# A change to a kernel

A Trainium2 kernel in raw Bass. Each change is traced through the code before it is run; then its result is given, and at the end why.

## The inputs

From the reference program:

~~~python
kernel_name = 'mk_prb_d1_jaxref_r4_b799e8'
~~~

The reference program's inputs, by name, type and shape:

~~~text
L0_attn_x: float32 [16, 1024, 256]
L0_attn_Wq: float32 [256, 256]
L0_attn_bq: float32 [256]
L0_attn_Wk: float32 [256, 256]
L0_attn_bk: float32 [256]
L0_attn_Wv: float32 [256, 256]
L0_attn_bv: float32 [256]
L0_attn_Wo: float32 [256, 256]
L0_attn_bo: float32 [256]
L0_attn_token_positions: int32 [512]
L0_ffn_W_fc: float32 [1024, 256]
L0_ffn_W_proj: float32 [256, 1024]
~~~

## The kernel

This version passes the check below. Parts that the changes do not touch are left out, as marked.

~~~python
from contextlib import ExitStack
import numpy as np
import concourse.bass as bass
from concourse import mybir
F32, F32R, BF16, I32 = mybir.dt.float32, mybir.dt.float32r, mybir.dt.bfloat16, mybir.dt.int32
ALU, ACT, AX = mybir.AluOpType, mybir.ActivationFunctionType, mybir.AxisListType
P = 128
B, S, D = 16, 1024, 256
H, DK, F = 16, 16, 1024
NF = DK // 2
THETA, LN_EPS, SCALE = 10000.0, 1e-5, 1.0 / DK ** 0.5
BETA, THRESHOLD, STEPS = 0.9, 1.0, 5
# ... lines 13 to 20 left out
MASKED = -1e30
BOUND_HALF = 131 / 256
HEADROOM = 60.0 / SCALE
GAP_LIMIT = (64.0 / SCALE + HEADROOM) / (BOUND_HALF + 0.5)
# ... lines 25 to 37 left out
CARRIED = 2
# ... lines 39 to 70 left out
VALUES_AT = {(0, 0): (0, 0), (0, 3): (0, 1), (0, 4): (1, 0), (1, 0): (1, 1), (1, 3): (2, 0), (1, 4): (2, 1)}
VALUES_BARE = {(0, 0): (0, 0), (0, 3): (0, 1), (1, 3): (2, 0), (1, 4): (2, 1)}
TAKE_V_AT = {(0, 3): (0,), (1, 0): (1,), (1, 4): (2, 3)}
TAKE_V_BARE = {(0, 3): (0, 1), (1, 4): (2, 3)}
# ... lines 75 to 98 left out
Y_CARRIED_AT = (1, 0)
# ... lines 100 to 144 left out
def layer_kernel(nc, x, wqk, bqk, wv, bv, wfc, wproj, wo, bo, tables, consts, selectors, out):
    edges = spike_thresholds()
    with ExitStack() as ctx:
# ... lines 148 to 208 left out
        q_max, k_max, k_max1, k_low, gap, gap_all = (
            sb(n, [NG * H, 1]) for n in ("q_max", "k_max", "k_max1", "k_low", "gap", "gap_all"))
        flag = sb("flag", [1, 1], I32)
# ... lines 212 to 247 left out
        norm_ps, bound_step, shift_used, gap_done, gap_max, flag_done = (
            sem(n) for n in ("norm_ps", "bound_step", "shift_used", "gap_done", "gap_max", "flag_done"))
# ... lines 250 to 284 left out
        def _(sp):
# ... lines 286 to 384 left out
            def interval(b, att, last, more, norm, final=False, again=False, x_at=None):
                nb = b + 1
                d, nd = (b - B, nb - B) if again else (b, nb)
                for n in range(NSTEP):
                    if att and n == 0:
# ... lines 390 to 394 left out
                    if att and n == 1:
# ... lines 396 to 398 left out
                    if att and n == 5:
# ... lines 400 to 404 left out
                    if att and n == 8:
# ... lines 406 to 411 left out
                    if att and n == 10:
                        gather(b, 1, last)
                        load_ring(b, d, 3, b * 2 * NUNIT + 4 * NU)
                    if att and n == 12:
# ... lines 416 to 418 left out
                    if more and n == 12:
                        load_rs(nb, nd, 0, att, again)
                    if final and n == 13:
                        load_back()
                    if att and n == 14:
                        gather(b, 2, last)
                    if more and n == 14:
# ... lines 426 to 428 left out
                        if not att:
                            sp.wait_ge(cleared, 4)
                        load_ring(nb, nd, 0, b * 2 * NUNIT + 6 * NU if att else None)
# ... lines 432 to 453 left out
            alone(sp, flag_done, 1)
            loose = sp.value_load(flag[0:1, 0:1], min_val=0, max_val=1)
# ... lines 456 to 464 left out
        def _(pool):
# ... lines 466 to 502 left out
            def widest_gap():
                alone(pool, gap_done, B)
                pool.partition_all_reduce(gap_all[:, :], gap[:, :], NG * H, bass.bass_isa.ReduceOp.max
# ... lines 506 to 517 left out
            def interval(b, att, last, more, norm, first=False, final=False, again=False):
# ... lines 519 to 521 left out
                for at in ((n, place) for n in range(NSTEP) for place in range(PLACES)):
# ... lines 523 to 527 left out
                    if att and place == 1 and diagonals(2 * n):
                        mask(b, 2 * n)
                    if att and place == 4 and diagonals(2 * n + 1):
                        mask(b, 2 * n + 1)
                    if more and at in SUM_QK_AT:
                        sum_qk(nb, SUM_QK_AT[at])
                    for i in expanded.get(at, ()) if more or final else ():
                        h_low(item, i)
                    if att and at == BIAS_HERE_AT:
                        for a in range(2):
                            add_bias(b, 1, a, again)
                    if more and at == BIAS_NEXT_AT:
                        if first:
                            pool.wait_ge(bias_done, 1)
                        for a in range(2):
                            add_bias(nb, 0, a, again)
            root(0)
            low_weight(2)
            interval(-1, False, False, True, True, first=True)
            interval(0, True, False, True, True)
            with nc.Fori(1, B - 2, engines=bass.OrderedEngineSet([pool.engine]), hint_back_edge=True) as b:
                interval(b, True, True, True, True)
            interval(B - 2, True, True, True, True)
            interval(B - 1, True, True, False, False, final=True)
            widest_gap()
            alone(pool, flag_done, 1)
            loose = pool.value_load(flag[0:1, 0:1], min_val=0, max_val=1)
            with pool.If(loose > 0):
                with pool.Fori(B, 2 * B) as b:
                    alone(pool, round_done, b - B + 1)
                    root(b + 1)
                    interval(b - 1, False, False, True, False, again=True)
                    interval(b, True, False, False, False, again=True)
        @block.scalar
        def _(act):
            def high_xT(tb, n):
                g, k = n // 2, n % 2
                act.wait_ge(xT_ps, tb * 4 + n + 1)
                act.activation(xT_hi[:, k, g * G:(g + 1) * G], xT_bank[n], ACT.Copy).then_inc(xT_hi_done, 1)
            def plane_qk(nb, u):
                act.wait_ge(rot_sum, nb * 4 + u + 1)
                if u >= 2:
                    act.wait_ge(planes_out[u % 2], (nb * 2 + 1) * 2 * 16)
                act.activation(planes[u % 2][:, :, :], rot[u % 2][:, :, :], ACT.Copy).then_inc(plane_hi, 1)
            def square_qk(nb, u, tb):
                act.wait_ge(rot_sum, nb * 4 + u + 1)
                if u == 0:
                    act.wait_ge(xT_ps, tb * 4 + 4)
                act.activation(squares[:, u, :, :], rot[u % 2][:, :, :], ACT.Square).then_inc(sq_done, 1)
            def take_v(b, n):
                act.wait_ge(v_ps, b * 4 + n + 1)
                act.activation(v_sb[:, 2 * n:2 * n + 2, :, 0:DK], v_bank[n].rearrange(
                    "p (t h d) -> p t h d", t=2, d=DK), ACT.Copy).then_inc(v_copied, 1)
            def rectify(nb, item, i):
                if i == 0:
                    act.wait_ge(plane_lo, nb * 4 + 3)
                    act.wait_ge(sq_done, nb * 4 + 3)
                elif i == 1:
                    act.wait_ge(planes_out[0], (nb * 2 + 2) * 2 * 16)
                elif i == 2:
                    act.wait_ge(plane_lo, nb * 4 + 4)
                    act.wait_ge(sq_done, nb * 4 + 4)
                elif i == 3:
                    act.wait_ge(planes_out[1], (nb * 2 + 2) * 2 * 16)
                else:
                    act.wait_ge(proj_done, item + i - HB + 1)
                act.wait_ge(fc_ps, item + i + 1)
                act.activation(h_sq[i % HB][:, :], fc_bank[i % 2], ACT.Relu).then_inc(relu_done, 1)
            def weigh(b, n, pr, last):
                before = BEFORE[n]
                if pr == 0 and (last or before >= 0):
                    act.wait_ge(pv_done, (b + before // NUNIT) * NSEG + WEIGHED_BY[before % NUNIT])
                m = 2 * n + pr
                act.wait_ge(scores_ps, b * 2 * NUNIT + m + 1)
                act.activation(probs[BUFFER[n]][:, 2 * pr:2 * pr + 2, :], pair[m % NSLOT][:, :, :],
                               ACT.Exp, scale=SCALE).then_inc(exp_done, 1)
            def high_weight(n):
                hi, whole = ((wqk_hi, wqk_in), (wv_hi, wv_in), (wfc_hi, wfc_in), (wproj_hi, wproj_in))[n]
                act.wait_ge(w_in[n], 16)
                act.activation(hi[:, :, :], whole[:, :, :], ACT.Copy).then_inc(w_hi[n], 1)
            def interval(b, att, last, more, norm, first=False, final=False, again=False):
                nb = b + 1
                tb = nb + again
                item = first_item(b, first, final, again)
                expanded = relu_of(first, final)
                take_v_at = TAKE_V_AT if last else TAKE_V_BARE
                for at in ((n, place) for n in range(NSTEP) for place in range(PLACES)):
                    n, place = at
                    if att and place != 2:
                        weigh(b, 2 * n + place // 3, place % 3, last)
                    for m in take_v_at.get(at, ()) if att else ():
                        take_v(b, m)
                    for m in T_AT.get(n, ()) if place == 2 and (more or final) else ():
                        high_xT(tb, m)
                    if more and at in PLANE_AT:
                        plane_qk(nb, PLANE_AT[at])
                    if more and at in SQUARE_AT:
                        square_qk(nb, SQUARE_AT[at], tb)
                    for i in expanded.get(at, ()) if more or final else ():
                        rectify(nb, item, i)
                    if first and at == (4, 4):
                        high_weight(3)
                    if first and at == (9, 4):
                        high_weight(1)
            high_weight(0)
            high_weight(2)
            interval(-1, False, False, True, True, first=True)
            act.wait_ge(w_lo[3], 1)
            act.wait_ge(consts_done, 2)
            act.wait_ge(bias_ps, 1)
            interval(0, True, False, True, True)
            with nc.Fori(1, B - 2, engines=bass.OrderedEngineSet([act.engine]), hint_back_edge=True) as b:
                interval(b, True, True, True, True)
            interval(B - 2, True, True, True, True)
            interval(B - 1, True, True, False, False, final=True)
            alone(act, flag_done, 1)
            loose = act.value_load(flag[0:1, 0:1], min_val=0, max_val=1)
            with act.If(loose > 0):
                with act.Fori(B, 2 * B) as b:
                    alone(act, round_done, b - B + 1)
                    interval(b - 1, False, False, True, False, again=True)
                    interval(b, True, False, False, False, again=True)
        @block.vector
        def _(dve):
            def low_weight(n):
                hi, lo, whole = ((wqk_hi, wqk_lo, wqk_in), (wv_hi, wv_lo, wv_in))[n]
                dve.wait_ge(w_hi[n], 1)
                dve.tensor_tensor(lo[:, :, :], whole[:, :, :], hi[:, :, :].bitcast(F32), ALU.subtract).then_inc(w_lo[n], 1)
            def small_constants():
                dve.wait_ge(consts_in, 16 * 3)
                dve.tensor_copy(sel[:, :], sel_in[:, :]
                                ).then_inc(consts_done, 1)
                dve.tensor_scalar(neg_bqk[:, :], bqk_sb[:, :], -1.0, None, ALU.mult).then_inc(consts_done, 1)
                dve.memset(gap[:, :], 0.0).then_inc(gap_clear, 1)
            def replicate_bias():
                dve.wait_ge(bias_in, 16 * 2)
                for k in range(KD):
                    dve.tensor_scalar(bv_rep[:, k, :], ident, 0.0, bv_sb[:, k:k + 1], ALU.mult, ALU.add
                                      ).then_inc(bias_rep, 1)
            def whole_bias():
                dve.wait_ge(bias_ps, 1)
                dve.tensor_tensor(bo_sb[:, :], bo_sb[:, :], bias_bank, ALU.add).then_inc(bias_done, 1)
            def statistics(xb, t):
                if t == 0:
                    dve.wait_ge(x_in, xb * 16 + 16)
                dve.bn_stats(stats[:, t, :], xn[:, t, :]).then_inc(stats_done, 1)
            def variance(xb):
                base = xb * 6
                dve.wait_ge(stats_done, xb * NT + NT)
                dve.tensor_tensor(mean_gap[:, :], stats[:, :, 1], stats[:, :, 4], ALU.subtract).then_inc(vec_step, 1)
                dve.tensor_tensor(mean[:, :], stats[:, :, 1], stats[:, :, 4], ALU.add).then_inc(vec_step, 1)
                dve.tensor_tensor(var[:, :], stats[:, :, 2], stats[:, :, 5], ALU.add).then_inc(vec_step, 1)
                dve.wait_ge(vec_step, base + 3)
                dve.tensor_tensor(mean_gap[:, :], mean_gap[:, :], mean_gap[:, :], ALU.mult).then_inc(vec_step, 1)
                dve.tensor_scalar(mean[:, :], mean[:, :], 0.5, None, ALU.mult).then_inc(vec_step, 1)
                dve.tensor_scalar(var[:, :], var[:, :], 1.0 / D, LN_EPS, ALU.mult, ALU.add).then_inc(vec_step, 1)
                dve.wait_ge(vec_step, base + 6)
                dve.scalar_tensor_tensor(var[:, :], mean_gap[:, :], 0.25, var[:, :], ALU.mult, ALU.add
                                         ).then_inc(var_done, 1)
            def normalise(xb, t):
                dve.wait_ge(rstd_done, xb + 1)
                dve.tensor_scalar(xn[:, t, :], xn[:, t, :], mean[:, t:t + 1], rstd[:, t:t + 1],
                                  ALU.subtract, ALU.mult).then_inc(xn_done, 1)
            def low_xT(tb, n):
                g, k = n // 2, n % 2
                cols = slice(g * G, (g + 1) * G)
                dve.wait_ge(xT_hi_done, tb * 4 + n + 1)
                dve.tensor_tensor(xT_lo[:, k, cols], xT_bank[n], xT_hi[:, k, cols].bitcast(F32),
                                  ALU.subtract).then_inc(xT_lo_done, 1)
            def rotate(nb, u, eo, used):
                g, is_k = u // 2, u % 2
                cos, sin = (table[:, n, g * G:(g + 1) * G] for n in range(2))
                part, part_b = rot[u % 2], rot_b[u % 2]
                bias = bqk_sb[:, 2 * is_k + eo:2 * is_k + eo + 1]
                neg_bias = neg_bqk[:, 2 * is_k + 1:2 * is_k + 2]
                bank = qk_bank[eo]
                dve.wait_ge(qk_ps, nb * 8 + 2 * u + eo + 1)
                if eo == 0:
                    if u < 2 and used is not None:
                        dve.wait_ge(proj_done, used)
                    if u >= 2:
                        dve.wait_ge(plane_lo, nb * 4 + u - 1)
                        dve.wait_ge(sq_done, nb * 4 + u - 1)
                    dve.scalar_tensor_tensor(part[:, 0, :], bank, bias, cos, ALU.add, ALU.mult)
                    dve.scalar_tensor_tensor(part[:, 1, :], bank, bias, sin, ALU.add, ALU.mult).then_inc(rot_even, 1)
                else:
                    if u >= 2:
                        dve.wait_ge(planes_out[u % 2], (nb * 2 + 1) * 2 * 16)
                    dve.scalar_tensor_tensor(part_b[:, 0, :], bank, neg_bias, sin, ALU.subtract, ALU.mult, reverse0=True)
                    dve.scalar_tensor_tensor(part_b[:, 1, :], bank, bias, cos, ALU.add, ALU.mult).then_inc(rot_done, 1)
            def low_qk(nb, u):
                dve.wait_ge(plane_hi, nb * 4 + u + 1)
                dve.tensor_tensor(rot_b[u % 2][:, :, :].bitcast(F32R), rot[u % 2][:, :, :], planes[u % 2][:, :, :].bitcast(F32), ALU.subtract
                                  ).then_inc(plane_lo, 1)
            def invert(b, k):
                dve.wait_ge(denom_in, (b * NQUAD + 2 * k + 2) * 16)
                dve.reciprocal(denom[:, :], denom[:, :]).then_inc(recip_done, 1)
            def divide(b, k):
                dve.wait_ge(numer_in[k], (b + 1) * 2 * 4 * 16)
                dve.wait_ge(recip_in, (b * KD + k + 1) * 16)
                dve.tensor_tensor(attn[:, k, :], attn[:, k, :], recip_rows[:, :], ALU.mult).then_inc(attn_done, 1)
            def finish(b, n, banks=o_bank):
                dve.wait_ge(fin_in[n], b * 16 + 16)
                dve.wait_ge(wo_ps, b * 4 + n + 1)
                dve.tensor_tensor(fin[n][:, :, :], banks[n].rearrange("p (t d) -> p t d", d=D), fin[n][:, :, :], ALU.add
                                  ).then_inc(out_done, 1)
            def bound(nb, bank):
                STEPS_HERE = 5
                base = nb * STEPS_HERE
                dve.wait_ge(norm_ps, nb + 1)
                dve.tensor_reduce(bound_max[0:96, :], bank[0:96, :], AX.X, ALU.max).then_inc(bound_step, 1)
                dve.wait_ge(bound_step, base + 1)
                for part, to in ((0, q_max), (1, k_max), (2, k_max1)):
                    dve.tensor_copy(to[:, :], bound_max[32 * part:32 * part + 32, :]).then_inc(bound_step, 1)
                dve.wait_ge(bound_step, base + 4)
                dve.tensor_tensor(k_max[:, :], k_max[:, :], k_max1[:, :], ALU.max).then_inc(bound_step, 1)
                dve.wait_ge(bound_step, base + 5)
                dve.tensor_scalar(k_low[:, :], k_max[:, :], -HEADROOM / BOUND_HALF, None, ALU.add).then_inc(low_done, 1)
                dve.wait_ge(gap_clear, 1)
                dve.wait_ge(gap_done, nb)
                dve.scalar_tensor_tensor(gap[:, :], q_max[:, :], k_max[:, 0:1], gap[:, :], ALU.add, ALU.max
                                         ).then_inc(gap_done, 1)
                dve.wait_ge(low_done, nb + 1)
                dve.tensor_scalar(shift[:, :], bank[0:32, :], k_low[:, 0:1], -BOUND_HALF, ALU.add, ALU.mult
# ... lines 752 to 758 stand in the diff
                dve.memset(row_max[:, :, :], 0.0).then_inc(max_step, 1)
                for m in range(NMAX):
                    h, qt = m // NT, m % NT
                    col = qt // (NT // NG) * H + (h % 2) * NTILE + h // 2
                    dve.wait_ge(max_ps, d * (NMAX + 1) + m + 1)
                    dve.tensor_tensor(flat[:, qt * P:(qt + 1) * P], flat[:, qt * P:(qt + 1) * P], causal, ALU.add
                                      ).then_inc(max_step, 1)
                    dve.wait_ge(max_step, d * (NMAX + 1) + m + 2)
                    dve.tensor_reduce(row_max[:, qt, col:col + 1], flat[:, 0:(qt + 1) * P], AX.X, ALU.max
                                      ).then_inc(max_done, 1)
                dve.wait_ge(max_ps, d * (NMAX + 1) + NMAX + 1)
                dve.tensor_tensor(shift[:, :], shift[:, :].bitcast(F32), pair[0][0:NG * H, 0, :], ALU.subtract
                                  ).then_inc(exact_done, 1)
            def activate_h(item, i):
                dve.wait_ge(relu_done, item + i + 1)
                sq, hi = h_sq[i % HB][:, :], h_hi[i % HB][:, :]
                dve.tensor_tensor(sq, sq, sq, ALU.mult).then_inc(sq_h, 1)
                dve.wait_ge(sq_h, item + i + 1)
                dve.tensor_copy(hi, sq).then_inc(h_hi_done, 1)
            def spikes(half, added, a, s, biased=None):
                base = (half * 2 + a) * STEPS
                y = y_sb[:, a, :]
                if s == 0:
                    dve.wait_ge(y_copied, half * 2 + a + 1)
                    dve.wait_ge(acc_done, added)
                    dve.tensor_scalar(count[:, :], y, edges[s], None, ALU.is_gt).then_inc(spike_step, 1)
                elif s < STEPS:
                    dve.wait_ge(spike_step, base + s)
                    dve.scalar_tensor_tensor(count[:, :], y, edges[s], count[:, :], ALU.is_gt, ALU.add
                                             ).then_inc(spike_step, 1)
                else:
                    if biased is None:
                        dve.wait_ge(rs_in[a], (B * 2 + 1) * 16)
                    else:
                        dve.wait_ge(rs_biased, biased)
                    dve.wait_ge(spike_step, base + STEPS)
                    dve.scalar_tensor_tensor(
                        rs[a][:, :, :], count[:, :].rearrange("p (t d) -> p t d", d=D), 1.0 / STEPS,
                        rs[a][:, :, :], ALU.mult, ALU.add).then_inc(acc_done, 1)
            def take_y(items, group):
                dve.wait_ge(proj_done, items)
                dve.tensor_copy(y_sb[:, group % 2, :], proj_bank).then_inc(y_copied, 1)
            def take_numer(b, quad, g, last):
                dve.wait_ge(pv_done, b * NSEG + GROUP_END[quad, g])
                if g == 0 and quad % 2 == 0 and (last or quad):
                    dve.wait_ge(numer_in[0 if quad else 1], (b * 2 + quad) * 4 * 16)
                    dve.wait_ge(denom_in, (b * NQUAD + quad) * 16)
                dve.tensor_copy(numer[quad % 2][:, g * G:(g + 1) * G], pv_bank).then_inc(numer_done, 1)
            def interval(b, att, last, more, norm, first=False, final=False, again=False, bare=False):
                nb = b + 1
                tb = nb + again
                item = first_item(b, first, final, again)
                expanded, y_at = relu_of(first, final), y_of(first, final)
                for at in ((n, place) for n in range(NSTEP) for place in range(PLACES)):
                    n, place = at
                    if last and at == Y_CARRIED_AT:
                        take_y(items_before(b, again), NTG - 1)
                    if (more or final) and at in y_at:
                        take_y(item + (y_at[at] + 1) * ITEMS_OF_GROUP, y_at[at])
                    if last and at == (0, 2):
                        take_numer(b - 1, *NUMER_AT[n], last)
                    if att and n and place == 2 and n in NUMER_AT:
                        take_numer(b, *NUMER_AT[n], last)
                    if last and at == INVERT_LAST:
                        invert(b - 1, 1)
                    if last and at == DIVIDE_LAST:
                        divide(b - 1, 1)
                    for m in T_AT.get(n, ()) if place == 2 and (more or final) else ():
                        low_xT(tb, m)
                    if more and at in ROTATE_AT:
                        if first and ROTATE_AT[at] == 0:
                            dve.wait_ge(table_in, 16)
                            dve.wait_ge(consts_done, 2)
                        for eo in range(2):
                            rotate(nb, ROTATE_AT[at], eo, items_before(b, again) if att else None)
                    if last and place == 2 and n in O_AT:
                        finish(b - 1, O_AT[n])
                    if more and at in LOW_QK_AT:
                        low_qk(nb, LOW_QK_AT[at])
                    if more and at == (NORM_AT, 2):
                        bound(nb, first_norm_bank if first else norm_bank)
                        if first:
                            replicate_bias()
                    for i in expanded.get(at, ()) if more or final else ():
                        activate_h(item, i)
                    if att and at == INVERT_AT:
                        invert(b, 0)
                    if att and at == DIVIDE_AT:
                        divide(b, 0)
                    if att and at in SPIKES_HERE:
                        a, s = SPIKES_HERE[at]
                        added, biased = (b * 2 + 1 + again) * 2 + a, b * 4 + 2 + a + 1
                        if not bare:
                            spikes(halves_before(b, again) - 1, added, a, s, biased)
                        elif s == STEPS:
                            alone(dve, rs_biased, biased)
                            dve.sem_inc(acc_done, 1)
                    if final and at in SPIKES_FINAL:
                        a = SPIKES_FINAL[at]
                        for s in range(STEPS + 1):
                            spikes(half_of(b, 1, first, final, again), B * 4 + a, a, s)
                    if more and at in SPIKES_NEXT:
                        a, s = SPIKES_NEXT[at]
                        spikes(half_of(b, 0, first, final, again), (nb * 2 + again) * 2 + a, a, s, nb * 4 + a + 1)
                    if norm:
                        for t in STATS_AT.get(at, ()):
                            statistics(nb + 1, t)
                        if at == VAR_AT:
                            variance(nb + 1)
                        for t in (XN_FIRST if first else XN_AT).get(at, ()):
                            normalise(nb + 1, t)
                    if first and at == (12, 4):
                        whole_bias()
                        low_weight(1)
            def last_output(b):
                take_numer(b, *NUMER_AT[0], True)
                invert(b, 1)
                divide(b, 1)
                for n in range(4):
                    finish(b, n, end_bank)
            dve.memset(q_ring[:, :, :, :].bitcast(F32), 0.0).then_inc(cleared, 1)
            dve.memset(pv_bank, 0.0).then_inc(cleared, 1)
            for t in range(NT):
                statistics(0, t)
            variance(0)
            small_constants()
            low_weight(0)
            for t in range(NT):
                normalise(0, t)
            interval(-1, False, False, True, True, first=True)
            interval(0, True, False, True, True, bare=True)
            with nc.Fori(1, B - 2, engines=bass.OrderedEngineSet([dve.engine]), hint_back_edge=True) as b:
                interval(b, True, True, True, True)
            interval(B - 2, True, True, True, True)
            interval(B - 1, True, True, False, False, final=True)
            last_output(B - 1)
            raise_flag()
            alone(dve, flag_done, 1)
            loose = dve.value_load(flag[0:1, 0:1], min_val=0, max_val=1)
# ... lines 898 to 910 left out
        def _(pe):
# ... lines 912 to 917 left out
            def transpose(b, tb, n, att, again):
                g, k = n // KD, n % KD
                pe.wait_ge(xn_done, tb * NT + 4 * g + 4)
                if n == 0 and att:
                    pe.wait_ge(y_copied, halves_before(b, again) * 2)
                elif n < 3 and att:
# ... lines 924 to 1008 left out
            def values_and_contract(b, m, turn, again):
                item, i = items_before(b, again) - NFC, NFC - CARRIED + m
# ... lines 1011 to 1055 left out
            def output(b, n):
                if n == 0:
                    pe.wait_ge(attn_done, (b + 1) * KD)
                    pe.wait_ge(xT_lo_done, (b + 2) * 4 + 4)
                else:
                    pe.wait_ge(out_done, b * 4 + n)
                multiply_out(o_bank[n], b, n)
            def norms(nb, bank):
                pe.wait_ge(rot_done, nb * 4 + 4)
                pe.wait_ge(sq_done, nb * 4 + 4)
                for rows, w, u, first, end in (
                        (0, by_one[0], 0, True, False), (32, by_one_twice, 1, True, True), (64, by_one[1], 3, True, True),
                        (0, by_one[1], 2, False, True)):
                    for eo in range(2):
                        ins = pe.matmul(bank[rows:rows + 32, :], w, squares[:, u, eo, :], start=first and eo == 0,
                                        stop=end and eo == 1, skip_group_check=True)
                ins.then_inc(norm_ps, 1)
            def exact(nb, d):
                flat = pair[0][:, :, :].rearrange("p a q -> p (a q)")
                for m in range(NMAX):
                    h, qt = m // NT, m % NT
                    quad, tile, rows = h // 4, h // 2 % 2, slice(64 * (h % 2), 64 * (h % 2) + 64)
                    slot = quad % 2
                    if m == 0:
                        pe.wait_ge(ring_in[0], (nb * 2 + 1) * RING_DMAS * 16)
                    else:
                        pe.wait_ge(max_done, d * NMAX + m)
                    if m and m % QMAX == 0:
                        pe.wait_ge(exact_ring[slot], (d * 2 + (quad + 1) // 2) * RING_DMAS * 16)
                    for g in range(qt * P // G + 1):
                        w = min(G, (qt + 1) * P - g * G)
                        ins = pe.matmul(flat[:, g * G:g * G + w], q_ring[rows, slot, tile, qt * P:(qt + 1) * P],
                                        k_ring[rows, slot, tile, g * G:g * G + w], start=True, stop=True)
                    ins.then_inc(max_ps, 1)
                pe.wait_ge(max_done, (d + 1) * NMAX)
                for t in range(NT // NG):
                    for g in range(NG):
                        ins = pe.matmul(pair[0][0:NG * H, 0, t * P:(t + 1) * P], row_max[:, g * (NT // NG) + t, :], ident,
                                        start=g == 0, stop=g == NG - 1)
                ins.then_inc(max_ps, 1)
                alone(pe, exact_ring[0], (d + 1) * 2 * RING_DMAS * 16)
            def scores(b, n, pr, last, bounded):
                quad = n // NU
                slot = quad % 2
                if n % NU == 0 and pr == 0:
                    pe.wait_ge(ring_in[slot], (b * 2 + quad // 2 + 1) * RING_DMAS * 16)
                m = 2 * n + pr
                if m >= NSLOT or last:
                    pe.wait_ge(exp_done, b * 2 * NUNIT + m - NSLOT + 1)
                if bounded and m == NORM_PAIR:
                    pe.wait_ge(shift_used, b + 2)
                for seg, (kt, g) in enumerate(UNITS[n % NU]):
                    to, q0 = column(n, seg), first_query(kt, g)
                    for half in range(2):
                        rows = slice(64 * half, 64 * half + 64)
                        ins = pe.matmul(pair[m % NSLOT][:, half, to:to + width(kt, g)],
                                        k_ring[rows, slot, pr, kt * P:(kt + 1) * P],
                                        q_ring[rows, slot, pr, q0:(g + 1) * G], start=True, stop=True)
                ins.then_inc(scores_ps, 1)
            def weigh(b, place, last):
                n, seg = WEIGHED[place]
                quad, (kt, g) = n // NU, UNITS[n % NU][seg]
                at, q0, end = column(n, seg), first_query(kt, g), GROUP_END[quad, g]
                pe.wait_ge(exp_done, b * 2 * NUNIT + 2 * n + 2)
                if diagonals(n):
                    pe.wait_ge(mask_done, b * NMASK + MASKS_BEFORE[n + 1])
                if quad == 0:
                    pe.wait_ge(v_copied, b * 4 + kt // 2 + 1)
                if place in GROUP_START and (place or last):
                    pe.wait_ge(numer_done, b * NQUAD * NG + quad * NG + g)
                for i in range(4):
                    ins = pe.matmul(pv_bank[32 * i:32 * i + VW, q0 - g * G:G], v_sb[:, kt, 4 * quad + i, :],
                                    probs[BUFFER[n]][:, i, at:at + width(kt, g)], start=place in GROUP_START,
                                    stop=place + 1 == end, skip_group_check=True)
                ins.then_inc(pv_done, 1)
            def run(b, segments, last):
                for x in segments:
                    weigh(b, WEIGHED.index(x), last)
            def interval(b, att, last, more, norm, first=False, final=False, again=False):
                nb = b + 1
                tb = nb + again
                item = first_item(b, first, final, again)
                turns = mlp_of(first, final)
                values_at = VALUES_AT if last else VALUES_BARE
                for at in ((n, place) for n in range(NSTEP) for place in range(PLACES)):
                    n, place = at
                    if att and place != 2:
                        scores(b, 2 * n + place // 3, place % 3, last, more)
                    if last and at == (0, 2):
                        run(b - 1, LAST_RUN, last)
                    if att and place == 2 and n in RUN_AT:
                        run(b, RUN_AT[n], last)
                    if more and at == (NORM_AT, 2):
                        if att:
                            pe.wait_ge(exp_done, b * 2 * NUNIT + NORM_PAIR - NSLOT + 1)
                        norms(nb, first_norm_bank if first else norm_bank)
                    for m in T_AT.get(n, ()) if place == 2 and (more or final) else ():
                        transpose(b, tb, m, att, again)
                    if last and place == 2 and n in O_AT:
                        output(b - 1, O_AT[n])
                    if att and at in values_at:
                        m, turn = values_at[at]
                        if last and m < CARRIED:
                            values_and_contract(b, m, turn, again)
                        else:
                            values_together(b, m, turn, again)
                    if more and at in QK_AT:
                        u, turn = QK_AT[at]
                        if first and (u, turn) == (0, 0):
                            pe.wait_ge(w_lo[0], 1)
                        query_key(nb, u, turn, tb)
                    for t in turns.get(at, ()) if more or final else ():
                        mlp_turn(b, nb, item, t, last, first, final, again)
                    if first and at == (12, 4):
                        pe.wait_ge(wo_in, 16)
                        pe.wait_ge(bias_rep, KD)
                        split_product(bias_bank, [(bv_rep[:, k, :], wo_sb[:, k, :]) for k in range(KD)]
                                      ).then_inc(bias_ps, 1)
            def last_output(b):
                run(b, LAST_RUN, True)
                pe.wait_ge(attn_done, (b + 1) * KD)
                for n in range(4):
                    multiply_out(end_bank[n], b, n)
            pe.wait_ge(consts_in, 16 * 3)
            interval(-1, False, False, True, True, first=True)
            pe.wait_ge(bias_done, 1)
            pe.wait_ge(shift_used, 1)
            pe.wait_ge(w_lo[1], 1)
            pe.wait_ge(cleared, 4)
            interval(0, True, False, True, True)
            with nc.Fori(1, B - 2, engines=bass.OrderedEngineSet([pe.engine]), hint_back_edge=True) as b:
                interval(b, True, True, True, True)
            interval(B - 2, True, True, True, True)
            interval(B - 1, True, True, False, False, final=True)
            last_output(B - 1)
            alone(pe, flag_done, 1)
            loose = pe.value_load(flag[0:1, 0:1], min_val=0, max_val=1)
            with pe.If(loose > 0):
                with pe.Fori(B, 2 * B) as b:
                    alone(pe, round_done, b - B + 1)
                    interval(b - 1, False, False, True, False, again=True)
                    exact(b, b - B)
                    interval(b, True, False, False, False, again=True)
                    last_output(b)
def rotary_tables():
    inv_freq = (np.float32(1.0) / np.float32(THETA) ** (np.arange(0, DK, 2, dtype=np.float32) / np.float32(DK))).astype(np.float32)
    angles = np.arange(S, dtype=np.float32)[None, :] * inv_freq[:, None]
    rows = np.tile(np.repeat(np.arange(NF), NTILE), 2)
    return np.stack([np.cos(angles), np.sin(angles)]).astype(np.float32)[:, rows, :]
def fixed_masks():
    i = np.arange(P)
    ident = (i[:, None] == i[None, :]).astype(np.float32)
    causal = np.where(i[None, :] <= i[:, None], 0.0, MASKED).astype(np.float32)
    head = i // 64 * NTILE + i % NTILE
    mine = (head[:, None] == np.arange(H)[None, :]).astype(np.float32)
    zero = np.zeros_like(mine)
    sel = [zero, mine, zero, mine, mine]
    return np.concatenate([ident, causal], axis=1), np.concatenate(sel, axis=1)
def kernel(**inputs):
    import concourse.bacc as _bacc
    from concourse.bass_utils import run_bass_kernel_spmd as _run
    a = {n.split("_", 1)[1]: np.ascontiguousarray(inputs[n]) for n in inputs}
    half, freq, tile = (v.ravel() for v in np.meshgrid(np.arange(2), np.arange(NF), np.arange(NTILE), indexing="ij"))
    column = (2 * tile + half) * DK + 2 * freq
    order = [column, column + 1]
    laid = {
        "x": a["attn_x"],
        "wqk": np.concatenate([a[w][o].T for w in ("attn_Wq", "attn_Wk") for o in order], axis=1),
        "bqk": np.stack([a[v][o] for v in ("attn_bq", "attn_bk") for o in order], axis=1),
        "wv": a["attn_Wv"].T,
        "bv": a["attn_bv"].reshape(KD, P).T,
        "wfc": a["ffn_W_fc"].T,
        "wproj": a["ffn_W_proj"].T,
        "wo": a["attn_Wo"].T,
        "bo": a["attn_bo"],
        "tables": rotary_tables(),
        "consts": fixed_masks()[0],
        "selectors": fixed_masks()[1],
    }
    nc = _bacc.Bacc("TRN2", target_bir_lowering=False, num_devices=1, dynamic_dma_scratch_size=1024)
    arrays, args = {}, []
    for name, v in laid.items():
        v = np.ascontiguousarray(v)
        arrays[f"in_{name}"] = v
        args.append(nc.dram_tensor(f"in_{name}", v.shape, mybir.dt.from_np(v.dtype), kind="ExternalInput").ap())
    args.append(nc.dram_tensor("out", (B, S, D), F32, kind="ExternalOutput").ap())
# ... lines 1242 to 1244 left out
~~~

## The check

Each version is built for the chip and then run in the instruction-level simulator with its race detector on. The run must end, and the outputs must be finite and agree with the reference within bounds. A version can fail by a data race, a semaphore race, a deadlock, NaN or inf, wrong values, a read of memory that it has not written, or a refusal by the build. The simulator fills memory that was never written with NaN and refuses most reads of bytes that still belong to an earlier tile.

## Change 1, to the kernel above

~~~diff
--- before.py
+++ after.py
@@ -752,7 +752,7 @@
                                   ).then_inc(shift_used, 1)
             def raise_flag():
                 dve.wait_ge(gap_max, 1)
-                dve.tensor_scalar(flag[:, :], gap_all[0:1, :], GAP_LIMIT, None, ALU.is_gt).then_inc(flag_done, 1)
+                dve.tensor_scalar(flag[:, :], gap_all[0:1, :], -1.0e30, None, ALU.is_gt).then_inc(flag_done, 1)
             def exact(nb, d):
                 flat = pair[0][:, :, :].rearrange("p a q -> p (a q)")
                 alone(dve, shift_out, (nb + 1) * NG * 16)
~~~

### Trace

1. The diff has one hunk. In `raise_flag`, the immediate of the compare on `gap_all[0:1, :]` goes from `GAP_LIMIT` to `-1.0e30`. The output is still `flag` ([1,1], I32), with the increment on `flag_done`. No shape, bank, index or semaphore count is edited.

2. Is the instruction legal and its data written? `-1.0e30` lies inside fp32 range, and the Trainium skill says in its Vector operand page that an immediate is fp32. `gap_all` is written by `partition_all_reduce`, and `dve.wait_ge(gap_max, 1)` stands before the read. `gap` starts from a memset of 0.0 and is folded with `ALU.max`, so it is at least 0. Hence `0 > -1e30` gives 1, always. `value_load(..., max_val=1)` accepts it.

3. The effect is on control: `loose > 0` is now true on every engine printed. After the normal pass, `Fori(B, 2 * B)` runs 16 rounds, b = 16..31. The normal outputs are rewritten by the exact path, so that path must be sound.

4. Does `max_step` line up? DVE `exact` gives 1 for the memset plus one per m, NMAX+1 per round. The wait is `d * (NMAX + 1) + m + 2`: at d=0, m=0 it is 2 (memset and first add); at m=NMAX-1 it is NMAX+1, the round's total. At d=15 the base is 15(NMAX+1). It closes.

5. Does `max_ps`/`max_done` lock? PE raises `max_ps` NMAX times and once more for the closing product. DVE waits for `d*(NMAX+1)+m+1`, then `d*(NMAX+1)+NMAX+1`. PE waits for `max_done` at `d*NMAX+m` before overwriting `flat`, and DVE raises it on the reduce. PE m=0, DVE m=0, PE m=1 alternate; neither is ahead of its producer. The closing product waits for `(d + 1) * NMAX`, so `pair[0]` is no longer being read.

6. Could the exact ring loads be counted wrongly? For quad 1 PE asks slot 1 for (2d+1) loads, for quad 2 slot 0 for (2d+1), for quad 3 slot 1 for (2d+2). The last `alone` asks slot 0 for 2(d+1). Each slot thus has two loads a round, consistent. The issuing SP lines are left out.

7. Are the PSUM accesses of `exact` legal? `flat` spans 1024 columns, but each matmul is at most G wide and starts at a multiple of G. Row halves alternate by h, yet each m waits for the DVE reduce of the previous m, which follows that PE result. No two row tiles meet in a bank.

8. Do the spike counts continue past B? Normal batches give 4 increments of `acc_done` each (the bare interval adds its two by `sem_inc`), 64 in all; the final interval waits for 64+a and leaves 66. In round b=16 the NEXT spikes have nb=16: `(16*2+1)*2+a` = 66+a. The HERE spikes have `(16*2+1+1)*2+a` = 68+a. Round 17 begins at 70. The series is unbroken up to b=31.

9. Does normalisation continue? The prologue makes item 0, the first interval item 1, and interval B-2 makes item B. The final interval transposes tb=16. A round's `tb = nb + again` is 17 at nb=16, and the pool calls `root(b + 1)` = 17. The matching DVE call lies in lines left out.

10. Does `bound` collide with the pool's read of `gap`? Its rewrite at nb=16 waits for `gap_done` 16, which holds, and DVE has already waited for `gap_max`, after the pool's reduce. Its `bound_step` base is nb*5 = 80 after 16 earlier calls, so it matches. `low_done` nb+1 = 17 matches too.

11. Do scores use stale slots? With last False, the first NSLOT pairs skip `exp_done`. PE has waited for `round_done` and then for the final `exact_ring[0]`. Previous pairs were consumed before the output products of `last_output`, which needed them. Whether that ring reload follows `exact_done` rests on left-out SP lines. Likewise `weigh` skips `numer_done` at place 0, and the preceding round's `last_output` needs `attn_done`, which depends on those copies.

12. Could the values differ? The exact path subtracts the row maximum instead of the bound; softmax is unchanged by such a shift. `exact` seeds `row_max` with 0 only for columns then summed, and `causal` masks the diagonal block.

13. The forecast leans towards a clean run. The edit only turns on a path whose printed counts continue without a gap. The riskiest new access is the DVE read of `flat` against the PE rewrite, closed by `pe.wait_ge(max_done, d * NMAX + m)`. What remains is the left-out SP and DVE round code, where a race could sit.

Verdict before the run: it passes the check (chance of passing: 77 in 100).

### Result

The version deadlocked.

~~~text
DeadlockException: Deadlock detected!
simulate(): machine quiescent with 21 timeline(s) still parked — deadlock:
  Core 0: DVE waits for an instruction of its own.
  The program has branches, so an instruction said to be still to come may never run.
  Core 0: DVE is stuck at I-7378 (RegisterAlu, just before kernel.py:784): y_copied (Sem182) is 67 and must be >= 68. DVE I-6406 (TensorCopy, kernel.py:800) adds 1 on each pass of its loop, and DVE is stuck in that loop at I-7378; 2 more instructions would add to it.
  Core 0: ACT is stuck at I-4671 (RegisterAlu, just before kernel.py:602): pv_done (Sem193) is 796 and must be >= 797. PE I-16272 (Matmult, kernel.py:1127) adds 1 on each pass of its loop, and PE is stuck in that loop at I-16716; 47 more instructions would add to it.
  Core 0: PE is stuck at I-16716 (Matmult, kernel.py:1127): numer_done (Sem194) is 132 and must be >= 133. DVE I-7325 (TensorCopy, kernel.py:806) adds 1 on each pass of its loop, and DVE is stuck in that loop at I-7378; 7 more instructions would add to it.
  Core 0: SP is stuck at I-1624 (EventSemaphore, just before kernel.py:365): recip_done (Sem19
~~~

## Trying a fix

DVE stands before line 784 with `y_copied` at 67, needing 68. The passes before the rounds give 64. In round b=16, `interval(b - 1, ..., again=True)` copies three groups; the fourth, `NTG - 1`, is left for `Y_CARRIED_AT`, where `take_y` asks for `last`. The round's attention interval has `last` False, so only 67 exist when its HERE spikes want 68. PE likewise skips `values_and_contract`. The ACT wait for `pv_done` 797 and the PE wait for `numer_done` 133 follow from DVE; the SP line is cut. The new immediate made `loose` 1 and entered these rounds. A repair must supply the carried contraction and copy without setting `last`, which also runs batch b-1's attention tail. PE must switch its value schedule, and ACT is switched with it.

~~~diff
--- before.py
+++ after.py
@@ -611,5 +611,5 @@
                 item = first_item(b, first, final, again)
                 expanded = relu_of(first, final)
-                take_v_at = TAKE_V_AT if last else TAKE_V_BARE
+                take_v_at = TAKE_V_AT if last or again else TAKE_V_BARE
                 for at in ((n, place) for n in range(NSTEP) for place in range(PLACES)):
                     n, place = at
@@ -812,5 +812,5 @@
                 for at in ((n, place) for n in range(NSTEP) for place in range(PLACES)):
                     n, place = at
-                    if last and at == Y_CARRIED_AT:
+                    if att and (last or again) and at == Y_CARRIED_AT:
                         take_y(items_before(b, again), NTG - 1)
                     if (more or final) and at in y_at:
@@ -1137,5 +1137,5 @@
                 item = first_item(b, first, final, again)
                 turns = mlp_of(first, final)
-                values_at = VALUES_AT if last else VALUES_BARE
+                values_at = VALUES_AT if last or again else VALUES_BARE
                 for at in ((n, place) for n in range(NSTEP) for place in range(PLACES)):
                     n, place = at
@@ -1156,5 +1156,5 @@
                     if att and at in values_at:
                         m, turn = values_at[at]
-                        if last and m < CARRIED:
+                        if (last or again) and m < CARRIED:
                             values_and_contract(b, m, turn, again)
                         else:
~~~

The round's PE now contracts the two carried items, ACT takes values in the matching order, and DVE's fourth copy brings `y_copied` to 68 before the spikes need it. Each later round again adds four. The main risk is in left-out code: the carried buffers must survive `exact`, and waits in `values_and_contract` must hold with `again`. The rest of the round path is also unproven, so a second hidden fault may show. A pass is moderately likely. Chance of passing: 68 in 100.

The patched version passed the check.

The run confirms that the repeat rounds, entered through the forced flag, now finish race-free with outputs within the check's bounds; the patched version was not run on a chip. The patch cures the fault and gives up no part of the change. No hunk was run alone, so none is proven necessary or sufficient. The 64 copies before the rounds and the three in round 16 rest partly on the left-out `y_of`. That the carried buffers survive `exact`, and that the waits in `values_and_contract` hold with `again`, rests on the run alone, since those lines are left out.

## Why change 1 failed

The rule comes from the code and the message: a wait behind which its own in-order queue holds the only increment never ends. A chip would hang too. In the kernel before the change, a `flag` of 0 kept these rounds from running, so the fault lay dormant.

The trace in hindsight. The forecast was wrong. Step 8 failed: it asked whether "the spike counts continue past B" and recounted `acc_done` (66+a, 68+a) only. It assumed that the other wait at s == 0, on `y_copied`, kept pace. One pass over both waits of `spikes`, with the flags of the repeat calls in hand, would have exposed the missing copy.

No step compared PE's `if last and m < CARRIED` or the choice of `VALUES_BARE` with the repeat calls either. Step 11 looked at `last` being False only for `exp_done` and `numer_done`. Step 12 is loose: the memset zeroes all of `row_max`, and the columns that no reduce overwrites add 0 in the sum over g, an argument it did not work out. Step 13 declared that the printed counts "continue without a gap", although no step had counted `y_copied`. It also placed the remaining risk in left-out code, while the guard `if last and at == Y_CARRIED_AT` that drops the copy is printed. Steps 2 and 3, on the forced branch, hold.

To carry over. When a change turns on a branch that the test otherwise skips, take each flag with which that branch calls a shared routine and list what it suppresses. Check every wait in the branch, not one semaphore per helper, for enough increments that are still issued and do not themselves stand behind that wait.
